# A change to a kernel

A Trainium2 kernel in raw Bass. Each change is traced through the code before it is run; then its result is given, and at the end why.

## The inputs

From the reference program:

~~~python
kernel_name = 'mk_macaron_d1_jaxref_r8_663ae5'
_drawn_inputs = setup_inputs
def setup_inputs(seed: int=0):
    np.random.seed(seed)
    _w = jnp.asarray
    def _L0_attn_setup():
        import jax, jax.numpy as jnp
        import numpy as np
        import math
        DIM_EMB = 128
        DIM_QK = 128
        DIM_V = 128
        NORM_FACT = 1.0 / math.sqrt(DIM_EMB)
        key = jax.random.key(seed)
        k0, k1, k2, k3 = jax.random.split(key, 4)
        x = jax.random.normal(k0, (4, 512, DIM_EMB), dtype=jnp.float32)
        s = 1.0 / math.sqrt(DIM_EMB)
        Wq = jax.random.uniform(k1, (DIM_QK, DIM_EMB), jnp.float32, -s, s)
        Wk = jax.random.uniform(k2, (DIM_QK, DIM_EMB), jnp.float32, -s, s)
        Wv = jax.random.uniform(k3, (DIM_V, DIM_EMB), jnp.float32, -s, s)
        return {'x': x, 'Wq': Wq, 'Wk': Wk, 'Wv': Wv}
    _L0_attn_in = _L0_attn_setup()
    def _L0_ffn_setup():
        import jax, jax.numpy as jnp
        import numpy as np
        TOP_K = 8
        key = jax.random.key(seed)
        ks = jax.random.split(key, 6)
        B, S, D, F, E = (2, 128, 128, 64, 64)
        x = jax.random.normal(ks[0], (B, S, D), dtype=jnp.float32)
        centroids = jax.random.normal(ks[1], (E, D), dtype=jnp.float32) * 0.05
        expert_biases = jnp.zeros((E,), dtype=jnp.float32)
        Ws_up = jax.random.normal(ks[2], (D, F), dtype=jnp.float32) / np.sqrt(D)
        Ws_down = jax.random.normal(ks[3], (F, D), dtype=jnp.float32) / np.sqrt(F)
        W_up = jax.random.normal(ks[4], (E, D, F), dtype=jnp.float32) / np.sqrt(D)
        W_down = jax.random.normal(ks[5], (E, F, D), dtype=jnp.float32) / np.sqrt(F)
        return {'x': x, 'centroids': centroids, 'expert_biases': expert_biases, 'Ws_up': Ws_up, 'Ws_down': Ws_down, 'W_up': W_up, 'W_down': W_down}
    _L0_ffn_in = _L0_ffn_setup()
    _d = {'L0_attn_x': _L0_attn_in['x'], 'L0_attn_Wq': _L0_attn_in['Wq'], 'L0_attn_Wk': _L0_attn_in['Wk'], 'L0_attn_Wv': _L0_attn_in['Wv'], 'L0_ffn_centroids': _L0_ffn_in['centroids'], 'L0_ffn_expert_biases': _L0_ffn_in['expert_biases'], 'L0_ffn_Ws_up': _L0_ffn_in['Ws_up'], 'L0_ffn_Ws_down': _L0_ffn_in['Ws_down'], 'L0_ffn_W_up': _L0_ffn_in['W_up'], 'L0_ffn_W_down': _L0_ffn_in['W_down']}
    _x0 = _d['L0_attn_x']
    _d['L0_attn_x'] = jax.random.normal(jax.random.fold_in(jax.random.key(seed), 1), (1, 2048, 128), dtype=_x0.dtype)
    del _x0
    return _d
def setup_inputs(seed=0):
    import zlib
    import numpy as np
    out = dict(_drawn_inputs(seed))
    spreads = {'L0_ffn_expert_biases': (0.0, 0.1)}
    factors = {}
    for name, (base, spread) in spreads.items():
        noise = np.random.default_rng([zlib.crc32(name.encode()), seed]).standard_normal(out[name].shape)
        drawn = base * np.exp(spread * noise) if base else spread * noise
        out[name] = jnp.asarray(drawn.astype(out[name].dtype))
    for name, factor in factors.items():
        out[name] = (out[name] * factor).astype(out[name].dtype)
    return out
~~~

## The kernel

This version passes the check below. Parts that the changes do not touch are left out, as marked.

~~~python
from contextlib import ExitStack
import concourse.bass as bass
from concourse import mybir
F32 = mybir.dt.float32
F32R = mybir.dt.float32r
ALU = mybir.AluOpType
ACT = mybir.ActivationFunctionType
AX = mybir.AxisListType.X
P = 128
CH = 512
TPC = CH // P
EPS = 1e-5
TOP = 8
LAG = 4
NS, NG, NGP = 3, 3, 5
NB = 5
FIRST_DMA = 5
GAP, EVERY = 12, 8
GT = 2
PRE = 8
LEAD = 2
T_XT, T_AFF = 12, 13
SHARE = (0, 0, 1, 7)
LOWEST = -3.4e38
TINY = 1e-15
def macaron_kernel(nc, x_d, wup_d, wdn_d, wsup_d, wsdn_d, cent_d, bias_d, wq_d, wk_d, wv_d, gates_d, out_d):
    T, D = x_d.shape
    E = cent_d.shape[1]
    F = wsup_d.shape[1]
    assert D == P and 2 * F == P and 2 * E == P and T % CH == 0
    NT = T // P
    NCH = T // CH
    PAIRS = E // 2
    UNITS = PAIRS + 1
    NQ = NT // GT
    GW = GT * P
    KB = T // CH
    NORM = 1.0 / float(D) ** 0.5
    NR = 4
    WP = 8
    PW = E * F // WP
    BY_PE = list(range(1, FIRST_DMA)) + list(range(FIRST_DMA + GAP, UNITS, EVERY))
    BY_DMA = [u for u in range(1, UNITS) if u not in BY_PE]
    ND, NP = len(BY_DMA), len(BY_PE)
    SP = 2
    x_v = x_d.rearrange("(t p) d -> p t d", p=P)
    out_v = out_d.rearrange("(t p) d -> p t d", p=P)
    with ExitStack() as ctx:
        def sb(name, shape, dt=F32, stack=ctx):
            return stack.enter_context(nc.sbuf_tensor(name, shape, dt))
        def sem(name):
            return ctx.enter_context(nc.semaphore(name))
        x = sb("x", [P, NT, D])
        ident = sb("ident", [P, P])
        spread = sb("spread", [P, E], F32R)
        wup = [sb("wup_hi", [P, E * F], F32R), sb("wup_lo", [P, E * F], F32R)]
        wdn = [sb("wdn_hi", [P, PAIRS, D], F32R), sb("wdn_lo", [P, PAIRS, D], F32R)]
        early = ctx.enter_context(ExitStack())
        xnT_b = [sb("xnT_hi_b", [P, 2, CH], F32R, early)]
        xn_b, cwT_b1 = sb("xn_b", [P, TPC, D], F32, early), sb("cwT_b1", [P, CH], F32R, early)
        xnT_b.append(sb("xnT_lo_b", [P, 2, CH], F32R, early))
        biased_b, aff_b = sb("biased_b", [P, TPC, E], F32, early), sb("aff_b", [P, TPC, E], F32, early)
        early.close()
# ... lines 64 to 66 left out
        SM = E + F + 3 * D
# ... lines 68 to 71 left out
        cen = [s[:, 0:E] for s in small]
        wsup = [s[:, E:E + F] for s in small]
        wq, wk, wv = ([s[:, E + F + i * D:E + F + (i + 1) * D] for s in small] for i in range(3))
        cwT_0 = sb("cwT_0", [P, CH], F32R)
        stat = sb("stat", [P, 2, TPC, 6])
        mv = sb("mv", [P, 2, TPC, 2])
        rs = sb("rs", [P, 2, 4, TPC])
        rec = sb("rec", [P, TPC, E])
        sil = sb("sil", [P, TPC, E])
        rest = sb("rest", [P, TPC, E])
        top = sb("top", [P, TPC, TOP])
        wsum = sb("wsum", [P, 2, TPC])
        cw2 = sb("cw2", [P, TPC, 2 * E])
        ffn = ctx.enter_context(ExitStack())
        sel = sb("sel", [P, NP, 2, F], F32R, ffn)
        gates = sb("gates", [E, CH], F32, ffn)
        wide = sb("wide", [P, NB, CH], F32, ffn)
        xnT_a = [sb("xnT_hi_a", [P, 2, CH], F32R, ffn), sb("xnT_lo_a", [P, 2, CH], F32R, ffn)]
        xn_a, cwT_a1 = sb("xn_a", [P, TPC, D], F32, ffn), sb("cwT_a1", [P, CH], F32R, ffn)
        biased_a, aff_a = sb("biased_a", [P, TPC, E], F32, ffn), sb("aff_a", [P, TPC, E], F32, ffn)
        silu = sb("silu", [P, NS, CH], F32, ffn)
        gated = sb("gated", [P, NG, CH], F32, ffn)
        with ExitStack() as first:
            raw = sb("raw", [P, NR, PW], F32, first)
# ... lines 96 to 100 left out
            rawd = sb("rawd", [F, D], F32, first)
        gpart = [sb("gpart_hi", [P, NGP, CH], F32R, ffn), sb("gpart_lo", [P, NGP, CH], F32R, ffn)]
        ffn.close()
        xnT, xn, cwT = [xnT_a, xnT_b], [xn_a, xn_b], [[cwT_0, cwT_a1], [cwT_0, cwT_b1]]
        biased, aff = [biased_a, biased_b], [aff_a, aff_b]
        pT = [sb("pT_hi", [P, 2, NT, GW], F32R), sb("pT_lo", [P, 2, NT, GW], F32R)]
        prow = sb("prow", [P, T])
# ... lines 108 to 111 left out
        oT = sb("oT", [P, GW])
        bank = [ctx.enter_context(nc.psum_tensor(f"bank{i}", [P, CH], F32)) for i in range(4)]
        lrow = ctx.enter_context(nc.psum_tensor("lrow", [P, 4 * CH], F32))
        hid = [lrow[:, 0:CH], lrow[:, CH:2 * CH]]
        gate = [lrow[:, 2 * CH:3 * CH], lrow[:, 3 * CH:4 * CH]]
        yacc = [bank[0], bank[1]]
        mp, mq = bank[2], bank[3]
        tb, ob = [bank[2], bank[3]], [bank[0], bank[1]]
# ... lines 120 to 128 left out
        s_sel = sem("sel_piece_made")
        s_gates, s_gout = sem("gates_copied"), sem("gates_stored")
        s_wide = [sem(f"gates_spread{i}") for i in range(NB)]
        s_hid, s_gate = sem("hidden_ready"), sem("gate_ready")
        s_silu, s_gated = sem("silu_done"), sem("gated_done")
        s_ghi, s_glo, s_glop = sem("gated_hi_done"), sem("gated_lo_done_dve"), sem("gated_lo_done_pool")
        s_down = sem("down_done")
        s_dve = sem("dve_step")
        p_st, p_rs, p_xn, p_xT, p_hi, p_lo = (sem("p_" + n) for n in ("stats", "rstd", "xn", "xT", "hi", "lo"))
        p_aff, p_affs, p_bias, p_max, p_sil, p_top, p_w, p_inv, p_cw, p_cwT, p_cwr = (
            sem("p_" + n) for n in ("aff", "aff_read", "biased", "max", "sil", "top", "w", "inv", "cw", "cwT", "cwT_read"))
# ... lines 140 to 142 left out
        a_l, a_mx, a_exp, a_t, a_thi, a_tlo = (sem("a_" + n) for n in ("logits", "max", "exp", "pT", "pT_hi", "pT_lo"))
        a_o, a_oc, a_oT, a_x = (sem("a_" + n) for n in ("o", "o_copied", "oT", "x"))
# ... lines 145 to 148 left out
        def proj_parts(c, k):
            return [(kT[h][:, c * CH:(c + 1) * CH], qT[h][:, c * CH:(c + 1) * CH],
                     v[h][:, c * TPC:(c + 1) * TPC, :].rearrange("p t d -> p (t d)"))[k] for h in range(2)]
        def pe_unit(R):
            return R // NP * UNITS + BY_PE[R % NP]
        def dma_unit(G):
            return G // ND * UNITS + BY_DMA[G % ND]
        def on_pool(u):
            return u % 2 == 1
        def lows(U, pool):
            units = [u for u in range(UNITS) if on_pool(u) == pool]
            return U // UNITS * len(units) + sum(u <= U % UNITS for u in units)
        def wait_low(eng, U):
            pool = on_pool(U % UNITS)
            eng.wait_ge(s_glop if pool else s_glo, lows(U, pool))
        def flat(t):
            return t[:, :, :].rearrange("p t d -> p (t d)")
        def low_part(eng, U):
            m = P if U % UNITS else F
            eng.wait_ge(s_ghi, U + 1)
            return eng.tensor_tensor(gpart[1][0:m, U % NGP, :], gated[0:m, U % NG, :],
                                     gpart[0][0:m, U % NGP, :].bitcast(F32), ALU.subtract)
        def piece(k, part):
            w = (wup[part], flat(wdn[part]))[k % 2]
            return w[:, (k // 2) * PW:(k // 2 + 1) * PW]
        block = ctx.enter_context(nc.Block())
        @block.sync
        def _(sp):
            def load_x(c):
                sp.dma_start(x[:, c * TPC:(c + 1) * TPC, :], x_v[:, c * TPC:(c + 1) * TPC, :]).then_inc(s_x[c], 16)
            load_x(0)
            for src, lo, n in ((cent_d, 0, E), (wsup_d, E, F), (wq_d, E + F, D),
                               (wk_d, E + F + D, D), (wv_d, E + F + 2 * D, D)):
                sp.dma_start(raws[:, lo:lo + n], src).then_inc(s_small, 16)
            sp.dma_start(rawd[:, :], wsdn_d).then_inc(s_small, 16)
            sp.dma_start(bias[:, :], bias_d.partition_broadcast(P)).then_inc(s_bias, 16)
            def load_piece(k):
                if k >= NR:
                    sp.wait_ge(s_w, k - NR + 1)
                src = (wup_d, wdn_d)[k % 2][:, (k // 2) * PW:(k // 2 + 1) * PW]
                sp.dma_start(raw[:, k % NR, :], src).then_inc(s_raw[k % NR], 16)
            for k in range(PRE + NR):
                if NR <= k < NR + NCH - 1:
                    load_x(k - NR + 1)
                load_piece(k)
            for n in range(2 * NCH):
                sp.wait_ge(s_gates, n + 1)
                sp.dma_start(gates_d[n], gates[:, :]).then_inc(s_gout, 16)
                sp.wait_ge(s_gout, 16 * (n + 1))
                for i, u in enumerate(BY_DMA):
                    G = n * ND + i
                    if n == 0 and NB <= i < NB + 2 * WP - PRE - NR:
                        load_piece(PRE + NR + i - NB)
                    if G >= NB:
                        sp.wait_ge(s_gated, dma_unit(G - NB) + 1)
                    for e in range(2):
                        sp.dma_start(wide[e * F:(e + 1) * F, G % NB, :], gates_d[n, 2 * u - 2 + e, :].partition_broadcast(F)
                                     ).then_inc(s_wide[G % NB], 16)
            for c in range(NCH):
                sp.wait_ge(e_x, NCH + c + 1)
                sp.dma_start(out_v[:, c * TPC:(c + 1) * TPC, :], x[:, c * TPC:(c + 1) * TPC, :]).then_inc(s_out, 16)
            sp.wait_ge(s_out, 16 * NCH)
        @block.gpsimd
        def _(pool):
            steps = [0]
            def link(ins):
                steps[0] += 1
                ins.then_inc(s_pool, 1)
                pool.wait_ge(s_pool, steps[0])
            def rstd(k, n, stats, done):
                pool.wait_ge(stats, n + 1)
                ve, y = (rs[:, k, i, :] for i in range(2))
                link(nc.gpsimd.tensor_scalar(ve, mv[:, k, :, 1], EPS, None, ALU.add))
                nc.gpsimd.tensor_tensor(y, ve, mhalf[:, :], ALU.pow).then_inc(done, 1)
            def piece_lo(k):
                pool.wait_ge(s_whi, k + 1)
                nc.gpsimd.tensor_tensor(piece(k, 1), raw[:, k % NR, :], piece(k, 0).bitcast(F32), ALU.subtract).then_inc(s_w, 1)
            def weights(n):
                pool.wait_ge(p_sil, n + 1)
                pool.wait_ge(p_top, n + 1)
                link(nc.gpsimd.tensor_tensor(rec[:, :, :], rec[:, :, :], sil[:, :, :], ALU.mult))
                nc.gpsimd.tensor_tensor(rec[:, :, :], rec[:, :, :], rest[:, :, :], ALU.mult).then_inc(p_w, 1)
            def normed_weights(n):
                pool.wait_ge(p_inv, n + 1)
                inv = wsum[:, 1, :].unsqueeze(2).to_broadcast([P, TPC, E])
                nc.gpsimd.tensor_tensor(rest[:, :, :].bitcast(F32R), rec[:, :, :], inv, ALU.mult)
                link(nc.gpsimd.tensor_tensor(cw2[:, :, 0:E], rec[:, :, :], inv, ALU.mult))
                nc.gpsimd.tensor_tensor(cw2[:, :, E:2 * E], cw2[:, :, 0:E], rest[:, :, :], ALU.subtract).then_inc(p_cw, 1)
            link(nc.gpsimd.memset(ident[:, :], 0.0))
            nc.gpsimd.affine_select(out=ident[:, :], in_=ident[:, :], compare_op=ALU.not_equal, fill=1.0,
                                    base=0, pattern=[[-1, P]], channel_multiplier=1).then_inc(s_id, 1)
            link(nc.gpsimd.memset(mhalf[:, :], -0.5))
            for f in range(2):
                for c in range(NCH):
# ... lines 243 to 248 left out
                    for u in range(UNITS):
                        if on_pool(u):
                            low_part(nc.gpsimd, n * UNITS + u).then_inc(s_glop, 1)
                        if n == 0 and u % 2 == 0 and PRE + u // 2 < 2 * WP:
                            piece_lo(PRE + u // 2)
                        if c + 1 < NCH:
                            if u == 4:
                                rstd(0, n + 1, p_st, p_rs)
                            if u == 22:
                                weights(n + 1)
                            if u == 25:
                                normed_weights(n + 1)
                        if f == 0 and c and u == 14:
                            rstd(1, c - 1, e_st, e_rs)
# ... lines 263 to 265 left out
        def _(act):
            def silu_unit(u, n):
                U = n * UNITS + u
                m = P if u else F
                act.wait_ge(s_hid, U + 1)
                if U >= NS:
                    act.wait_ge(s_gated, U - NS + 1)
                nc.scalar.activation(silu[0:m, U % NS, :], hid[U % 2][0:m, :], ACT.Silu).then_inc(s_silu, 1)
            def hi_unit(u, n):
                U = n * UNITS + u
                m = P if u else F
                act.wait_ge(s_gated, U + 1)
                if U >= NGP:
                    act.wait_ge(s_down, U - NGP + 1)
                nc.scalar.copy(gpart[0][0:m, U % NGP, :], gated[0:m, U % NG, :]).then_inc(s_ghi, 1)
            def pro_hi(n):
                act.wait_ge(p_xT, n + 1)
                nc.scalar.copy(xnT[n // NCH][0][:, n % 2, :], mp[:, :]).then_inc(p_hi, 1)
            def pro_sil(n):
                act.wait_ge(p_affs, n + 1)
                nc.scalar.activation(sil[:, :, :], aff[n // NCH][:, :, :], ACT.Silu).then_inc(p_sil, 1)
            def pro_cwT(n):
                act.wait_ge(p_cwT, n + 1)
                nc.scalar.copy(cwT[n // NCH][n % 2][:, :], mp[:, :]).then_inc(p_cwr, 1)
                if n:
                    act.wait_ge(s_gout, 16 * n)
                nc.scalar.copy(gates[:, :], mp[0:E, :]).then_inc(s_gates, 1)
            def epi_y(n):
                act.wait_ge(s_down, (n + 1) * UNITS)
                if n:
                    act.wait_ge(e_yT, n)
                nc.scalar.mul(yT[:, :], yacc[n % 2][:, :], 0.5).then_inc(e_y, 1)
            def epi_hi(c):
                act.wait_ge(e_xT, c + 1)
                nc.scalar.copy(x2T[0][:, :], mq[:, :]).then_inc(e_hi, 1)
            def epi_proj_hi(c, k):
                act.wait_ge(e_pr, 3 * c + k + 1)
                nc.scalar.copy(proj_parts(c, k)[0], proj_bank(c, k)).then_inc(e_prhi, 1)
            def piece_hi(k):
                act.wait_ge(s_raw[k % NR], 16 * (k // NR + 1))
                nc.scalar.copy(piece(k, 0), raw[:, k % NR, :]).then_inc(s_whi, 1)
            def make_sel(k):
                run = FIRST_DMA - 1
                at, src = ((slice(0, run), slice(0, run)), (slice(run, NP), slice(BY_PE[run] - 1, PAIRS, EVERY)))[k]
                cols = spread[:, :].bitcast(F32).rearrange("p (i e) -> p i e", e=2)[:, src, :]
                nc.scalar.copy(sel[:, at, :, :], cols.unsqueeze(3).to_broadcast([P, at.stop - at.start, 2, F])).then_inc(s_sel, 1)
            act.wait_ge(s_small, 16 * 6)
            nc.scalar.copy(small[0][:, :], raws[:, :]).then_inc(s_wh, 1)
            nc.scalar.copy(wsdn[0][:, :], rawd[:, :]).then_inc(s_wh, 1)
            act.wait_ge(s_spread, 1)
            make_sel(0)
            for f in range(2):
                for c in range(NCH):
                    n = f * NCH + c
                    if c == 0:
                        if f == 0:
# ... lines 322 to 327 left out
                                piece_hi(k)
                            for u in range(LEAD):
                                silu_unit(u, n)
                            for k in range(1, SP):
                                make_sel(k)
                            pro_cwT(n)
                    for u in range(UNITS):
                        if c or u >= LEAD:
# ... lines 336 to 338 left out
                        if u or c:
                            hi_unit(*((u - 1, n) if u else (UNITS - 1, n - 1)))
                        if c + 1 < NCH:
                            if u == 12:
                                pro_hi(n + 1)
                            if u == 18:
                                pro_sil(n + 1)
                            if u == 31:
                                pro_cwT(n + 1)
                        if c:
                            if u == 5:
# ... lines 350 to 364 left out
                if f == 0:
# ... lines 366 to 378 left out
                    def o_copy(g):
                        act.wait_ge(a_o, g + 1)
                        if g:
                            act.wait_ge(a_oT, g)
                        nc.scalar.copy(oT[:, :], ob[g % 2][:, 0:GW]).then_inc(a_oc, 1)
# ... lines 384 to 397 left out
                            epi_proj_hi(NCH - 1, 2)
                    pro_sil(NCH)
                    o_copy(NQ - 2)
                    for k in range(SP):
                        make_sel(k)
                    o_copy(NQ - 1)
                    for u in range(LEAD):
                        silu_unit(u, NCH)
                    pro_cwT(NCH)
        @block.vector
        def _(dve):
            steps = [0]
            def link(ins):
                steps[0] += 1
                ins.then_inc(s_dve, 1)
                dve.wait_ge(s_dve, steps[0])
            def gate_unit(u, n):
                U = n * UNITS + u
                dve.wait_ge(s_silu, U + 1)
                if U >= NG:
                    dve.wait_ge(s_ghi, U - NG + 1)
                    wait_low(dve, U - NG)
                if u == 0:
                    nc.vector.tensor_copy(gated[0:F, U % NG, :], silu[0:F, U % NS, :]).then_inc(s_gated, 1)
                    return
                if u in BY_DMA:
                    G = n * ND + BY_DMA.index(u)
                    dve.wait_ge(s_wide[G % NB], 32 * (G // NB + 1))
                    g = wide[:, G % NB, :]
                else:
                    R = n * NP + BY_PE.index(u)
                    dve.wait_ge(s_gate, R + 1)
                    g = gate[R % 2]
                nc.vector.tensor_tensor(gated[:, U % NG, :], silu[:, U % NS, :], g, ALU.mult).then_inc(s_gated, 1)
            def lo_unit(u, n):
                if not on_pool(u):
                    low_part(nc.vector, n * UNITS + u).then_inc(s_glo, 1)
            def raw_stats(k, c, tiles):
                for i in tiles:
                    ins = nc.vector.bn_stats(stat[:, k, i, :], x[:, c * TPC + i, :])
                return ins
            def stats(k, c, done, tiles=range(TPC)):
                link(raw_stats(k, c, tiles))
                for i in range(TPC):
                    ins = nc.vector.bn_aggr(mv[:, k, i, :], stat[:, k, i, :])
                ins.then_inc(done, 1)
            def normed(k, n, c, dst, ready, done, tiles=range(TPC)):
                if 0 in tiles:
                    dve.wait_ge(ready, n + 1)
                    ve, y, t, r = (rs[:, k, i, :] for i in range(4))
                    link(nc.vector.tensor_tensor(t, y, ve, ALU.mult))
                    link(nc.vector.scalar_tensor_tensor(out=t, in0=t, scalar=-0.5, in1=y, op0=ALU.mult, op1=ALU.mult))
                    link(nc.vector.scalar_tensor_tensor(out=r, in0=t, scalar=1.5, in1=y, op0=ALU.add, op1=ALU.mult))
                for i in tiles:
                    nc.vector.tensor_scalar(dst[:, i, :], x[:, c * TPC + i, :], mv[:, k, i, 0:1],
                                            rs[:, k, 3, i:i + 1], ALU.subtract, ALU.mult).then_inc(done, 1)
            def pro_lo(n):
                dve.wait_ge(p_hi, n + 1)
                hi, lo = (a[:, n % 2, :] for a in xnT[n // NCH])
                nc.vector.tensor_tensor(lo, mp[:, :], hi.bitcast(F32), ALU.subtract).then_inc(p_lo, 1)
            def bc(ap):
                return ap.unsqueeze(1).to_broadcast([P, TPC, E])
            def pro_aff(n, step):
                f = n // NCH
                ps = mp[:, 0:TPC * E].rearrange("p (t e) -> p t e", e=E)
                if step == 0:
                    dve.wait_ge(p_aff, n + 1)
                    link(nc.vector.tensor_scalar(rec[:, :, :], ps, 0.0, 2 * TINY, ALU.is_ge, ALU.mult))
                    nc.vector.scalar_tensor_tensor(out=aff[f][:, :, :], in0=ps, scalar=TINY, in1=rec[:, :, :],
                                                   op0=ALU.subtract, op1=ALU.add).then_inc(p_affs, 1)
                else:
                    nc.vector.tensor_tensor(biased[f][:, :, :], ps, bc(bias[:, :]), ALU.add).then_inc(p_bias, 1)
            def pro_top(n, step):
                b = biased[n // NCH]
                if step == 0:
                    dve.wait_ge(p_affs, n + 1)
                    nc.vector.reciprocal(rec[:, :, :], aff[n // NCH][:, :, :])
                if step == 1:
                    dve.wait_ge(p_bias, n + 1)
                    for i in range(TPC):
                        ins = nc.vector.max(top[:, i, :], b[:, i, :])
                    ins.then_inc(p_max, 1)
                if step == 2:
                    dve.wait_ge(p_max, n + 1)
                    for i in range(TPC):
                        ins = nc.vector.match_replace(rest[:, i, :], top[:, i, :], b[:, i, :], LOWEST)
                    link(ins)
                    nc.vector.tensor_tensor(rest[:, :, :], rest[:, :, :], b[:, :, :], ALU.not_equal).then_inc(p_top, 1)
# ... lines 486 to 496 left out
            def pro_sum(n):
                dve.wait_ge(p_w, n + 1)
                link(nc.vector.tensor_reduce(wsum[:, 0, :], rec[:, :, :], AX, ALU.add))
                link(nc.vector.tensor_scalar(wsum[:, 0, :], wsum[:, 0, :], 1e-8, None, ALU.add))
                nc.vector.reciprocal(wsum[:, 1, :], wsum[:, 0, :]).then_inc(p_inv, 1)
# ... lines 502 to 505 left out
            def epi_lo(c):
                dve.wait_ge(e_hi, c + 1)
                nc.vector.tensor_tensor(x2T[1][:, :], mq[:, :], x2T[0][:, :].bitcast(F32), ALU.subtract).then_inc(e_lo, 1)
# ... lines 509 to 512 left out
            def epi_stats(c):
                dve.wait_ge(e_x, c + 1)
                stats(1, c, e_st)
            def max_bank(t, j):
                dve.wait_ge(a_l, KB * t + j + 1)
                return nc.vector.reduce_max(pmax[:, j:j + 1], lrow[:, j * CH:(j + 1) * CH], AX)
# ... lines 519 to 526 left out
            for f in range(2):
                for c in range(NCH):
# ... lines 529 to 543 left out
                    for u in range(UNITS):
# ... lines 545 to 547 left out
                        if c + 1 < NCH:
# ... lines 549 to 551 left out
                                raw_stats(0, c + 1, (0, 1))
                            if u == 2:
                                stats(0, c + 1, p_st, (2, 3))
                            if u == 6:
                                normed(0, n + 1, c + 1, xn[f], p_rs, p_xn, (0, 1))
                            if u == 8:
                                normed(0, n + 1, c + 1, xn[f], p_rs, p_xn, (2, 3))
                            if u == 12:
                                pro_lo(n + 1)
                            if u == 15:
                                pro_aff(n + 1, 0)
                            if u == 16:
                                pro_aff(n + 1, 1)
                            if u == 18:
                                pro_top(n + 1, 0)
                            if u == 20:
                                pro_top(n + 1, 1)
                            if u == 22:
                                pro_top(n + 1, 2)
                            if u == 24:
                                pro_sum(n + 1)
                        if c:
                            if u == 9:
# ... lines 575 to 603 left out
                if f == 0:
# ... lines 605 to 651 left out
                    add_o(NQ - 1)
                    dve.wait_ge(a_x, NQ)
        @block.tensor
        def _(pe):
            def product(out, a, b):
                nc.tensor.matmul(out, a[0], b[1], start=True, stop=False)
                nc.tensor.matmul(out, a[1], b[0], start=False, stop=False)
                return nc.tensor.matmul(out, a[0], b[0], start=False, stop=True)
            def up(u, n):
                U = n * UNITS + u
                if n == 0 and u and (u - 1) % (PAIRS // WP) == 0:
                    pe.wait_ge(s_w, 2 * ((u - 1) // (PAIRS // WP)) + 1)
                if U >= 2:
                    pe.wait_ge(s_silu, U - 1)
                w = [a[:, (u - 1) * P:u * P] for a in wup] if u else wsup
                product(hid[U % 2][0:P if u else F, :], w, [a[:, n % 2, :] for a in xnT[n // NCH]]).then_inc(s_hid, 1)
            def spread_gate(u, n):
                if u in BY_PE:
                    i = BY_PE.index(u)
                    R = n * NP + i
                    if R >= 2:
                        pe.wait_ge(s_gated, pe_unit(R - 2) + 1)
                    if n % NCH == 0 and i in (0, FIRST_DMA - 1):
                        pe.wait_ge(s_sel, n // NCH * SP + (1 if i == 0 else 2))
                    one = sel[:, i, :, :].rearrange("p e f -> p (e f)")
                    nc.tensor.matmul(gate[R % 2], one, cwT[n // NCH][n % 2][:, :], start=True, stop=True).then_inc(s_gate, 1)
            def down(u, n):
                U = n * UNITS + u
                m = P if u else F
                if n == 0 and u and (u - 1) % (PAIRS // WP) == 0:
                    pe.wait_ge(s_w, 2 * ((u - 1) // (PAIRS // WP)) + 2)
                if u == 0 and n % NCH >= 2:
                    pe.wait_ge(e_y, n - 1)
                wait_low(pe, U)
                w = [a[:, u - 1, :] for a in wdn] if u else [a[:, :] for a in wsdn]
                g = [a[0:m, U % NGP, :] for a in gpart]
                y = yacc[n % 2][:, :]
                nc.tensor.matmul(y, w[0], g[1], start=(u == 0), stop=False)
                nc.tensor.matmul(y, w[1], g[0], start=False, stop=False)
                nc.tensor.matmul(y, w[0], g[0], start=False, stop=(u == UNITS - 1)).then_inc(s_down, 1)
            def turn(src, ps, done):
                for i in range(TPC):
                    ins = nc.tensor.transpose(ps[:, i * P:(i + 1) * P], src[:, i * P:(i + 1) * P], ident[:, :])
                ins.then_inc(done, 1)
            def turn_tiles(src, ps, ready, n, done):
# ... lines 697 to 699 left out
                ins.then_inc(done, 1)
            def pro_xT(n):
                if n:
                    pe.wait_ge(s_gates, n)
                turn_tiles(xn[n // NCH], mp, p_xn, n, p_xT)
            def pro_aff(n):
                pe.wait_ge(p_lo, n + 1)
                for i in range(TPC):
                    ins = product(mp[:, i * E:(i + 1) * E], [a[:, n % 2, i * P:(i + 1) * P] for a in xnT[n // NCH]], cen)
                ins.then_inc(p_aff, 1)
            def pro_cw(n):
                pe.wait_ge(p_cw, n + 1)
                turn(flat(cw2), mp, p_cwT)
            def epi_yT(n):
                pe.wait_ge(e_y, n + 1)
                if 0 < n <= NCH:
                    pe.wait_ge(e_prlo, 3 * n - 2 if n == NCH - 1 else 3 * n)
                elif n:
                    pe.wait_ge(e_x, n)
                turn(yT, mq, e_yT)
            def epi_xT(c):
                turn_tiles(xn2, mq, e_xn, c, e_xT)
# ... lines 722 to 739 left out
            for f in range(2):
                for c in range(NCH):
# ... lines 742 to 746 left out
                        for u in range(LEAD):
                            up(u, n)
                        pro_cw(n)
                    pe.wait_ge(p_cwr, n + 1)
                    for u in range(UNITS):
                        if c or u >= LEAD:
                            up(u, n)
# ... lines 754 to 756 left out
                        elif c:
                            down(UNITS - LAG + u, n - 1)
                        if c + 1 < NCH:
                            if u == 11:
                                pro_xT(n + 1)
                            if u == 14:
                                pro_aff(n + 1)
                            if u == 30:
                                pro_cw(n + 1)
                        if c:
                            if u == 8:
# ... lines 768 to 853 left out
def kernel(L0_attn_x, L0_attn_Wq, L0_attn_Wk, L0_attn_Wv, L0_ffn_centroids, L0_ffn_expert_biases,
# ... lines 855 to 861 left out
    e, _, f = w_up.shape
# ... lines 863 to 876 left out
    args = [nc.dram_tensor("in_" + n, a.shape, mybir.dt.from_np(a.dtype), kind="ExternalInput").ap() for n, a in arrays.items()]
    gates = nc.dram_tensor("gates_dram", (2 * (b * s // CH), e, CH), F32, kind="Internal").ap()
    out = nc.dram_tensor("out_dram", (b * s, d), F32, kind="ExternalOutput").ap()
# ... lines 880 to 883 left out
~~~

## The check

Each version is built for the chip and then run in the instruction-level simulator with its race detector on. The run must end, and the outputs must be finite and agree with the reference within bounds. A version can fail by a data race, a semaphore race, a deadlock, NaN or inf, wrong values, a read of memory that it has not written, or a refusal by the build. The simulator fills memory that was never written with NaN and refuses most reads of bytes that still belong to an earlier tile.

## Change 1, to the kernel above

~~~diff
--- before.py
+++ after.py
@@ -1,3 +1,4 @@
+import itertools
 from contextlib import ExitStack
 import concourse.bass as bass
 from concourse import mybir
@@ -12,10 +13,11 @@
 EPS = 1e-5
 TOP = 8
 LAG = 4
-NS, NG, NGP = 3, 3, 5
-NB = 5
-FIRST_DMA = 5
-GAP, EVERY = 12, 8
+NG, NGP = 3, 5
+NH = 4
+NB = 6
+EARLY = 4
+STORE = 30
 GT = 2
 PRE = 8
 LEAD = 2
@@ -39,10 +41,6 @@
     NR = 4
     WP = 8
     PW = E * F // WP
-    BY_PE = list(range(1, FIRST_DMA)) + list(range(FIRST_DMA + GAP, UNITS, EVERY))
-    BY_DMA = [u for u in range(1, UNITS) if u not in BY_PE]
-    ND, NP = len(BY_DMA), len(BY_PE)
-    SP = 2
     x_v = x_d.rearrange("(t p) d -> p t d", p=P)
     out_v = out_d.rearrange("(t p) d -> p t d", p=P)
     with ExitStack() as ctx:
@@ -57,7 +55,7 @@
         wdn = [sb("wdn_hi", [P, PAIRS, D], F32R), sb("wdn_lo", [P, PAIRS, D], F32R)]
         early = ctx.enter_context(ExitStack())
         xnT_b = [sb("xnT_hi_b", [P, 2, CH], F32R, early)]
-        xn_b, cwT_b1 = sb("xn_b", [P, TPC, D], F32, early), sb("cwT_b1", [P, CH], F32R, early)
+        xn_b, _ = sb("xn_b", [P, TPC, D], F32, early), sb("gap_b", [P, CH], F32, early)
         xnT_b.append(sb("xnT_lo_b", [P, 2, CH], F32R, early))
         biased_b, aff_b = sb("biased_b", [P, TPC, E], F32, early), sb("aff_b", [P, TPC, E], F32, early)
         early.close()
@@ -72,7 +70,7 @@
         cen = [s[:, 0:E] for s in small]
         wsup = [s[:, E:E + F] for s in small]
         wq, wk, wv = ([s[:, E + F + i * D:E + F + (i + 1) * D] for s in small] for i in range(3))
-        cwT_0 = sb("cwT_0", [P, CH], F32R)
+        cwT = sb("cwT", [P, CH], F32R)
         stat = sb("stat", [P, 2, TPC, 6])
         mv = sb("mv", [P, 2, TPC, 2])
         rs = sb("rs", [P, 2, 4, TPC])
@@ -83,13 +81,12 @@
         wsum = sb("wsum", [P, 2, TPC])
         cw2 = sb("cw2", [P, TPC, 2 * E])
         ffn = ctx.enter_context(ExitStack())
-        sel = sb("sel", [P, NP, 2, F], F32R, ffn)
+        sel = sb("sel", [P, EARLY, 2, F], F32R, ffn)
         gates = sb("gates", [E, CH], F32, ffn)
         wide = sb("wide", [P, NB, CH], F32, ffn)
         xnT_a = [sb("xnT_hi_a", [P, 2, CH], F32R, ffn), sb("xnT_lo_a", [P, 2, CH], F32R, ffn)]
-        xn_a, cwT_a1 = sb("xn_a", [P, TPC, D], F32, ffn), sb("cwT_a1", [P, CH], F32R, ffn)
+        xn_a = sb("xn_a", [P, TPC, D], F32, ffn)
         biased_a, aff_a = sb("biased_a", [P, TPC, E], F32, ffn), sb("aff_a", [P, TPC, E], F32, ffn)
-        silu = sb("silu", [P, NS, CH], F32, ffn)
         gated = sb("gated", [P, NG, CH], F32, ffn)
         with ExitStack() as first:
             raw = sb("raw", [P, NR, PW], F32, first)
@@ -101,7 +98,7 @@
             rawd = sb("rawd", [F, D], F32, first)
         gpart = [sb("gpart_hi", [P, NGP, CH], F32R, ffn), sb("gpart_lo", [P, NGP, CH], F32R, ffn)]
         ffn.close()
-        xnT, xn, cwT = [xnT_a, xnT_b], [xn_a, xn_b], [[cwT_0, cwT_a1], [cwT_0, cwT_b1]]
+        xnT, xn = [xnT_a, xnT_b], [xn_a, xn_b]
         biased, aff = [biased_a, biased_b], [aff_a, aff_b]
         pT = [sb("pT_hi", [P, 2, NT, GW], F32R), sb("pT_lo", [P, 2, NT, GW], F32R)]
         prow = sb("prow", [P, T])
@@ -112,8 +109,8 @@
         oT = sb("oT", [P, GW])
         bank = [ctx.enter_context(nc.psum_tensor(f"bank{i}", [P, CH], F32)) for i in range(4)]
         lrow = ctx.enter_context(nc.psum_tensor("lrow", [P, 4 * CH], F32))
-        hid = [lrow[:, 0:CH], lrow[:, CH:2 * CH]]
-        gate = [lrow[:, 2 * CH:3 * CH], lrow[:, 3 * CH:4 * CH]]
+        hid = [lrow[:, i * CH:(i + 1) * CH] for i in range(NH)]
+        gate = [bank[3][:, :], bank[1][:, :]]
         yacc = [bank[0], bank[1]]
         mp, mq = bank[2], bank[3]
         tb, ob = [bank[2], bank[3]], [bank[0], bank[1]]
@@ -149,12 +146,19 @@
         def proj_parts(c, k):
             return [(kT[h][:, c * CH:(c + 1) * CH], qT[h][:, c * CH:(c + 1) * CH],
                      v[h][:, c * TPC:(c + 1) * TPC, :].rearrange("p t d -> p (t d)"))[k] for h in range(2)]
-        def pe_unit(R):
-            return R // NP * UNITS + BY_PE[R % NP]
-        def dma_unit(G):
-            return G // ND * UNITS + BY_DMA[G % ND]
+        def early_unit(u, n):
+            return n % NCH == 0 and 1 <= u <= EARLY
+        def nth_gated(u, n):
+            return n * PAIRS + u
+        def nth_spread(u, n):
+            return n // NCH * EARLY + u - 1
+        def landed(u, n):
+            slot, last = (nth_gated(u, n) - 1) % NB, nth_gated(u, n) - 1
+            return sum(not early_unit(w % PAIRS + 1, w // PAIRS) for w in range(slot, last + 1, NB))
+        def slot_of(u, n):
+            return (nth_gated(u, n) - 1) % NB
         def on_pool(u):
-            return u % 2 == 1
+            return u % 3 != 0
         def lows(U, pool):
             units = [u for u in range(UNITS) if on_pool(u) == pool]
             return U // UNITS * len(units) + sum(u <= U % UNITS for u in units)
@@ -163,11 +167,20 @@
             eng.wait_ge(s_glop if pool else s_glo, lows(U, pool))
         def flat(t):
             return t[:, :, :].rearrange("p t d -> p (t d)")
+        def gated_at(U):
+            if on_pool(U % UNITS):
+                return gated[:, (lows(U, True) - 1) % NG, :]
+            return hid[U % NH]
         def low_part(eng, U):
             m = P if U % UNITS else F
             eng.wait_ge(s_ghi, U + 1)
-            return eng.tensor_tensor(gpart[1][0:m, U % NGP, :], gated[0:m, U % NG, :],
+            return eng.tensor_tensor(gpart[1][0:m, U % NGP, :], gated_at(U)[0:m, :],
                                      gpart[0][0:m, U % NGP, :].bitcast(F32), ALU.subtract)
+        def wait_hid_free(eng, U):
+            if on_pool(U % UNITS):
+                eng.wait_ge(s_gated, nth_gated(U % UNITS, U // UNITS))
+            else:
+                wait_low(eng, U)
         def piece(k, part):
             w = (wup[part], flat(wdn[part]))[k % 2]
             return w[:, (k // 2) * PW:(k // 2 + 1) * PW]
@@ -191,19 +204,29 @@
                 if NR <= k < NR + NCH - 1:
                     load_x(k - NR + 1)
                 load_piece(k)
-            for n in range(2 * NCH):
+            def store_gates(n):
                 sp.wait_ge(s_gates, n + 1)
                 sp.dma_start(gates_d[n], gates[:, :]).then_inc(s_gout, 16)
+            pieces = iter(range(PRE + NR, 2 * WP))
+            for n in range(2 * NCH):
+                if n % NCH == 0:
+                    store_gates(n)
                 sp.wait_ge(s_gout, 16 * (n + 1))
-                for i, u in enumerate(BY_DMA):
-                    G = n * ND + i
-                    if n == 0 and NB <= i < NB + 2 * WP - PRE - NR:
-                        load_piece(PRE + NR + i - NB)
-                    if G >= NB:
-                        sp.wait_ge(s_gated, dma_unit(G - NB) + 1)
+                for u in range(1, UNITS):
+                    if early_unit(u, n):
+                        continue
+                    w = nth_gated(u, n)
+                    if n == 0 and w > NB + EARLY:
+                        for k in itertools.islice(pieces, 1):
+                            load_piece(k)
+                    if u == STORE and n % NCH != NCH - 1:
+                        store_gates(n + 1)
+                    if w > NB:
+                        sp.wait_ge(s_gated, w - NB)
                     for e in range(2):
-                        sp.dma_start(wide[e * F:(e + 1) * F, G % NB, :], gates_d[n, 2 * u - 2 + e, :].partition_broadcast(F)
-                                     ).then_inc(s_wide[G % NB], 16)
+                        sp.dma_start(wide[e * F:(e + 1) * F, slot_of(u, n), :],
+                                     gates_d[n, 2 * u - 2 + e, :].partition_broadcast(F)
+                                     ).then_inc(s_wide[slot_of(u, n)], 16)
             for c in range(NCH):
                 sp.wait_ge(e_x, NCH + c + 1)
                 sp.dma_start(out_v[:, c * TPC:(c + 1) * TPC, :], x[:, c * TPC:(c + 1) * TPC, :]).then_inc(s_out, 16)
@@ -231,9 +254,7 @@
             def normed_weights(n):
                 pool.wait_ge(p_inv, n + 1)
                 inv = wsum[:, 1, :].unsqueeze(2).to_broadcast([P, TPC, E])
-                nc.gpsimd.tensor_tensor(rest[:, :, :].bitcast(F32R), rec[:, :, :], inv, ALU.mult)
-                link(nc.gpsimd.tensor_tensor(cw2[:, :, 0:E], rec[:, :, :], inv, ALU.mult))
-                nc.gpsimd.tensor_tensor(cw2[:, :, E:2 * E], cw2[:, :, 0:E], rest[:, :, :], ALU.subtract).then_inc(p_cw, 1)
+                nc.gpsimd.tensor_tensor(cw2[:, :, 0:E], rec[:, :, :], inv, ALU.mult).then_inc(p_cw, 1)
             link(nc.gpsimd.memset(ident[:, :], 0.0))
             nc.gpsimd.affine_select(out=ident[:, :], in_=ident[:, :], compare_op=ALU.not_equal, fill=1.0,
                                     base=0, pattern=[[-1, P]], channel_multiplier=1).then_inc(s_id, 1)
@@ -252,11 +273,11 @@
                         if n == 0 and u % 2 == 0 and PRE + u // 2 < 2 * WP:
                             piece_lo(PRE + u // 2)
                         if c + 1 < NCH:
-                            if u == 4:
+                            if u == 3:
                                 rstd(0, n + 1, p_st, p_rs)
-                            if u == 22:
+                            if u == 18:
                                 weights(n + 1)
-                            if u == 25:
+                            if u == 21:
                                 normed_weights(n + 1)
                         if f == 0 and c and u == 14:
                             rstd(1, c - 1, e_st, e_rs)
@@ -268,16 +289,22 @@
                 U = n * UNITS + u
                 m = P if u else F
                 act.wait_ge(s_hid, U + 1)
-                if U >= NS:
-                    act.wait_ge(s_gated, U - NS + 1)
-                nc.scalar.activation(silu[0:m, U % NS, :], hid[U % 2][0:m, :], ACT.Silu).then_inc(s_silu, 1)
+                dst = hid[U % NH]
+                if early_unit(u, n):
+                    if nth_gated(u, n) > NB:
+                        act.wait_ge(s_gated, nth_gated(u, n) - NB)
+                    dst = wide[:, slot_of(u, n), :]
+                nc.scalar.activation(dst[0:m, :], hid[U % NH][0:m, :], ACT.Silu).then_inc(s_silu, 1)
             def hi_unit(u, n):
                 U = n * UNITS + u
                 m = P if u else F
-                act.wait_ge(s_gated, U + 1)
+                if u:
+                    act.wait_ge(s_gated, nth_gated(u, n))
+                else:
+                    act.wait_ge(s_silu, U + 1)
                 if U >= NGP:
                     act.wait_ge(s_down, U - NGP + 1)
-                nc.scalar.copy(gpart[0][0:m, U % NGP, :], gated[0:m, U % NG, :]).then_inc(s_ghi, 1)
+                nc.scalar.copy(gpart[0][0:m, U % NGP, :], gated_at(U)[0:m, :]).then_inc(s_ghi, 1)
             def pro_hi(n):
                 act.wait_ge(p_xT, n + 1)
                 nc.scalar.copy(xnT[n // NCH][0][:, n % 2, :], mp[:, :]).then_inc(p_hi, 1)
@@ -286,7 +313,8 @@
                 nc.scalar.activation(sil[:, :, :], aff[n // NCH][:, :, :], ACT.Silu).then_inc(p_sil, 1)
             def pro_cwT(n):
                 act.wait_ge(p_cwT, n + 1)
-                nc.scalar.copy(cwT[n // NCH][n % 2][:, :], mp[:, :]).then_inc(p_cwr, 1)
+                if n % NCH == 0:
+                    nc.scalar.copy(cwT[:, :], mp[:, :]).then_inc(p_cwr, 1)
                 if n:
                     act.wait_ge(s_gout, 16 * n)
                 nc.scalar.copy(gates[:, :], mp[0:E, :]).then_inc(s_gates, 1)
@@ -304,16 +332,14 @@
             def piece_hi(k):
                 act.wait_ge(s_raw[k % NR], 16 * (k // NR + 1))
                 nc.scalar.copy(piece(k, 0), raw[:, k % NR, :]).then_inc(s_whi, 1)
-            def make_sel(k):
-                run = FIRST_DMA - 1
-                at, src = ((slice(0, run), slice(0, run)), (slice(run, NP), slice(BY_PE[run] - 1, PAIRS, EVERY)))[k]
-                cols = spread[:, :].bitcast(F32).rearrange("p (i e) -> p i e", e=2)[:, src, :]
-                nc.scalar.copy(sel[:, at, :, :], cols.unsqueeze(3).to_broadcast([P, at.stop - at.start, 2, F])).then_inc(s_sel, 1)
+            def make_sel():
+                cols = spread[:, 0:2 * EARLY].bitcast(F32).rearrange("p (i e) -> p i e", e=2)
+                nc.scalar.copy(sel[:, :, :, :], cols.unsqueeze(3).to_broadcast([P, EARLY, 2, F])).then_inc(s_sel, 1)
             act.wait_ge(s_small, 16 * 6)
             nc.scalar.copy(small[0][:, :], raws[:, :]).then_inc(s_wh, 1)
             nc.scalar.copy(wsdn[0][:, :], rawd[:, :]).then_inc(s_wh, 1)
             act.wait_ge(s_spread, 1)
-            make_sel(0)
+            make_sel()
             for f in range(2):
                 for c in range(NCH):
                     n = f * NCH + c
@@ -328,8 +354,6 @@
                                 piece_hi(k)
                             for u in range(LEAD):
                                 silu_unit(u, n)
-                            for k in range(1, SP):
-                                make_sel(k)
                             pro_cwT(n)
                     for u in range(UNITS):
                         if c or u >= LEAD:
@@ -339,11 +363,11 @@
                         if u or c:
                             hi_unit(*((u - 1, n) if u else (UNITS - 1, n - 1)))
                         if c + 1 < NCH:
-                            if u == 12:
+                            if u == 9:
                                 pro_hi(n + 1)
-                            if u == 18:
+                            if u == 15:
                                 pro_sil(n + 1)
-                            if u == 31:
+                            if u == 25:
                                 pro_cwT(n + 1)
                         if c:
                             if u == 5:
@@ -398,8 +422,7 @@
                             epi_proj_hi(NCH - 1, 2)
                     pro_sil(NCH)
                     o_copy(NQ - 2)
-                    for k in range(SP):
-                        make_sel(k)
+                    make_sel()
                     o_copy(NQ - 1)
                     for u in range(LEAD):
                         silu_unit(u, NCH)
@@ -413,22 +436,19 @@
                 dve.wait_ge(s_dve, steps[0])
             def gate_unit(u, n):
                 U = n * UNITS + u
+                if u == 0:
+                    return
                 dve.wait_ge(s_silu, U + 1)
-                if U >= NG:
-                    dve.wait_ge(s_ghi, U - NG + 1)
-                    wait_low(dve, U - NG)
-                if u == 0:
-                    nc.vector.tensor_copy(gated[0:F, U % NG, :], silu[0:F, U % NS, :]).then_inc(s_gated, 1)
-                    return
-                if u in BY_DMA:
-                    G = n * ND + BY_DMA.index(u)
-                    dve.wait_ge(s_wide[G % NB], 32 * (G // NB + 1))
-                    g = wide[:, G % NB, :]
+                if on_pool(u) and lows(U, True) > NG:
+                    dve.wait_ge(s_glop, lows(U, True) - NG)
+                g = wide[:, slot_of(u, n), :]
+                if early_unit(u, n):
+                    dve.wait_ge(s_gate, nth_spread(u, n) + 1)
+                    a, b = g, gate[(u + 1) % 2]
                 else:
-                    R = n * NP + BY_PE.index(u)
-                    dve.wait_ge(s_gate, R + 1)
-                    g = gate[R % 2]
-                nc.vector.tensor_tensor(gated[:, U % NG, :], silu[:, U % NS, :], g, ALU.mult).then_inc(s_gated, 1)
+                    dve.wait_ge(s_wide[slot_of(u, n)], 32 * landed(u, n))
+                    a, b = hid[U % NH], g
+                nc.vector.tensor_tensor(gated_at(U), a, b, ALU.mult).then_inc(s_gated, 1)
             def lo_unit(u, n):
                 if not on_pool(u):
                     low_part(nc.vector, n * UNITS + u).then_inc(s_glo, 1)
@@ -552,23 +572,23 @@
                                 raw_stats(0, c + 1, (0, 1))
                             if u == 2:
                                 stats(0, c + 1, p_st, (2, 3))
+                            if u == 5:
+                                normed(0, n + 1, c + 1, xn[f], p_rs, p_xn, (0, 1))
                             if u == 6:
-                                normed(0, n + 1, c + 1, xn[f], p_rs, p_xn, (0, 1))
-                            if u == 8:
                                 normed(0, n + 1, c + 1, xn[f], p_rs, p_xn, (2, 3))
+                            if u == 9:
+                                pro_lo(n + 1)
                             if u == 12:
-                                pro_lo(n + 1)
+                                pro_aff(n + 1, 0)
+                            if u == 13:
+                                pro_aff(n + 1, 1)
+                            if u == 14:
+                                pro_top(n + 1, 0)
                             if u == 15:
-                                pro_aff(n + 1, 0)
-                            if u == 16:
-                                pro_aff(n + 1, 1)
-                            if u == 18:
-                                pro_top(n + 1, 0)
+                                pro_top(n + 1, 1)
+                            if u == 17:
+                                pro_top(n + 1, 2)
                             if u == 20:
-                                pro_top(n + 1, 1)
-                            if u == 22:
-                                pro_top(n + 1, 2)
-                            if u == 24:
                                 pro_sum(n + 1)
                         if c:
                             if u == 9:
@@ -661,20 +681,22 @@
                 U = n * UNITS + u
                 if n == 0 and u and (u - 1) % (PAIRS // WP) == 0:
                     pe.wait_ge(s_w, 2 * ((u - 1) // (PAIRS // WP)) + 1)
-                if U >= 2:
-                    pe.wait_ge(s_silu, U - 1)
+                if U >= NH:
+                    wait_hid_free(pe, U - NH)
                 w = [a[:, (u - 1) * P:u * P] for a in wup] if u else wsup
-                product(hid[U % 2][0:P if u else F, :], w, [a[:, n % 2, :] for a in xnT[n // NCH]]).then_inc(s_hid, 1)
+                product(hid[U % NH][0:P if u else F, :], w, [a[:, n % 2, :] for a in xnT[n // NCH]]).then_inc(s_hid, 1)
             def spread_gate(u, n):
-                if u in BY_PE:
-                    i = BY_PE.index(u)
-                    R = n * NP + i
-                    if R >= 2:
-                        pe.wait_ge(s_gated, pe_unit(R - 2) + 1)
-                    if n % NCH == 0 and i in (0, FIRST_DMA - 1):
-                        pe.wait_ge(s_sel, n // NCH * SP + (1 if i == 0 else 2))
-                    one = sel[:, i, :, :].rearrange("p e f -> p (e f)")
-                    nc.tensor.matmul(gate[R % 2], one, cwT[n // NCH][n % 2][:, :], start=True, stop=True).then_inc(s_gate, 1)
+                if early_unit(u, n):
+                    if u > 2:
+                        pe.wait_ge(s_gated, nth_gated(u - 2, n))
+                    if u == 1:
+                        pe.wait_ge(s_sel, n // NCH + 1)
+                        if n:
+                            pe.wait_ge(a_tlo, 4 * NT)
+                    if u == 2 and n:
+                        pe.wait_ge(a_x, NQ)
+                    one = sel[:, u - 1, :, :].rearrange("p e f -> p (e f)")
+                    nc.tensor.matmul(gate[(u + 1) % 2], one, cwT[:, :], start=True, stop=True).then_inc(s_gate, 1)
             def down(u, n):
                 U = n * UNITS + u
                 m = P if u else F
@@ -709,7 +731,12 @@
                 ins.then_inc(p_aff, 1)
             def pro_cw(n):
                 pe.wait_ge(p_cw, n + 1)
-                turn(flat(cw2), mp, p_cwT)
+                if n % NCH == 0:
+                    turn(flat(cw2), mp, p_cwT)
+                else:
+                    for i in range(TPC):
+                        ins = nc.tensor.transpose(mp[0:E, i * P:(i + 1) * P], cw2[:, i, 0:E], ident[:, :])
+                    ins.then_inc(p_cwT, 1)
             def epi_yT(n):
                 pe.wait_ge(e_y, n + 1)
                 if 0 < n <= NCH:
@@ -747,7 +774,8 @@
                         for u in range(LEAD):
                             up(u, n)
                         pro_cw(n)
-                    pe.wait_ge(p_cwr, n + 1)
+                    if c == 0:
+                        pe.wait_ge(p_cwr, f + 1)
                     for u in range(UNITS):
                         if c or u >= LEAD:
                             up(u, n)
@@ -757,11 +785,11 @@
                         elif c:
                             down(UNITS - LAG + u, n - 1)
                         if c + 1 < NCH:
+                            if u == 8:
+                                pro_xT(n + 1)
                             if u == 11:
-                                pro_xT(n + 1)
-                            if u == 14:
                                 pro_aff(n + 1)
-                            if u == 30:
+                            if u == 24:
                                 pro_cw(n + 1)
                         if c:
                             if u == 8:
~~~

### Trace

1. The diff in order.
 - Constants: NS and the BY_PE/BY_DMA lists go. NH=4, NB=6, EARLY=4 and STORE=30 arrive.
 - SBUF: `cwT_b1` becomes `gap_b`; `cwT_a1` and `silu` go; one `cwT` remains; `sel` shrinks and `wide` grows.
 - PSUM: `hid` takes all four `lrow` banks; `gate` is `bank[3]`, `bank[1]`.
 - Helpers: new counts for `s_gated`, `s_gate`, `s_wide`; `on_pool` becomes `u % 3 != 0`; `gated_at` and `wait_hid_free` are new.
 - SP: gates stored at u=30, piece loads moved.
 - Pool: the low half of `cw2` is no longer written in `normed_weights`; steps move.
 - ACT: silu in place in `hid`, or into `wide` for early units; `cwT` copied at n=0 and n=4 only.
 - DVE: new operands, no unit 0 copy, earlier steps.
 - PE: new waits in `up` and `spread_gate`, a half-width `pro_cw`, fewer `p_cwr` waits.

2. Numbers: NCH=4, PAIRS=32, UNITS=33, NQ=8, NT=16. FFN bytes per partition, old: sel 3072, gates 2048, wide 10240, xnT 8192, xn+cwT 4096, biased/aff 2048, silu 6144, gated 6144, gpart 20480. New: sel 2048, wide 12288, xn 2048, no silu. These buffers shrink from 62464 to 55296, so no space pressure. `gap_b` has the bytes of `cwT_b1`, so the other b buffers keep their addresses. Lines 96 to 100 are left out.

3. `s_gated` now skips unit 0. `nth_gated(u,n)=32n+u`: n=0 gives 1..32, n=1 u=1 gives 33, n=7 u=32 gives 256. DVE increments once per u≥1, so the counts agree. `hi_unit` for u=0 waits on `s_silu` instead and reads `hid`, which unit 0's silu wrote on 64 rows.

4. Does the pool touch PSUM? `gated_at` gives SBUF `gated` for u%3≠0 and `hid` otherwise; only DVE runs `low_part` on the latter. Unit 0 is DVE's. DVE products take `hid` with `wide`, or `wide` with `gate`: one PSUM tensor input each, which the Trainium skill's PSUM page allows. Outputs to PSUM are F32. Legal.

5. Ring `gated`: pool units 1,2,4,5,7 take slots 0,1,2,0,1. Unit 5 has lows 4 and waits `s_glop >= 1`, unit 1's low. That low waited for its hi, so both readers are done.

6. Ring `hid`: `up(U)` waits for U-4. Unit 4 waits for unit 0's low by DVE, hence for ACT's hi. Unit 5 waits `s_gated >= 1`; unit 1's silu read precedes its product. Unit 7 waits low of 3, whose product overwrote `hid[3]`. Last, U=263 waits for U=259, n=7 u=28, pool: `s_gated >= 252`. Could DVE sit in `gate_unit(u)` while PE awaits a low that DVE has yet to issue? Lines 545 to 547 are left out, but the old `gate_unit` waited for low U-3 first, so in the passing kernel DVE issues low U-3 before gate U. Those lines are unchanged, so low U-4 is issued earlier and no cycle forms.

7. `wide` and `s_wide`: n=0 early units use slots 0..3 by ACT; w=5,6 use slots 4,5 with landed 1, wait 32. w=7 uses slot 0; SP waits `s_gated >= 1`; landed counts only index 6, so 32. w=13: landed 2, 64. At n=4 early indices 128..131 take slots 2..5; silu waits `s_gated >= 123..126`, the previous users. w=135 returns to slot 2 after `s_gated >= 129`. Each slot has two DMAs, 32 in all, and a slot's next pair is issued only after the consumer waited for the full value, so the shared-semaphore hazard of the Trainium skill's DMA page does not arise.

8. Attention alias: silu of unit 1 at n=4 writes `wide` slot 2 over `pT_hi`. It follows `o_copy(NQ-1)`, which waits `a_o >= 8`, after the last products from pT. `make_sel()` runs earlier, after `a_o >= 7`; `sel` is bytes 0..2047, inside g%2=0's half (16384 bytes), while g=7 uses the other half. Clear.

9. Gates order: store 0 and store 4 come at the chunk's start; stores 1,2,3,5,6,7 at u=30. ACT's `pro_cwT(n+1)` at u=25 waits `s_gout >= 16(n+1)`, already awaited by SP at the start of n. SP at u=30 waits `s_gates >= n+2`; DMAs through u=29 are already issued, enough for DVE and ACT to reach u=25. Chunk n+1 waits 16(n+2). `cwT` is read only by early units.

10. Pieces 12..15 load before w=11..14. Piece 12 needs `s_w >= 9` (pool u=0), and SP has only needed `s_gated >= 4`. Piece 15 needs `s_w >= 12` (pool u=6) and `s_gated >= 7`. PE first needs the seventh weight pair at unit 25. No cycle visible; ACT's placement is partly left out.

11. DVE stats stays at 2; moved steps: pool rstd 3, DVE normed 5 and 6, PE xT 8, ACT hi 9, DVE lo 9, PE aff 11, DVE aff 12 and 13, ACT sil 15, DVE top 14, 15, 17, pool weights 18, DVE sum 20, pool normed 21, PE cw 24, ACT cwT 25. Each producer is at the same or an earlier unit. At u=9 DVE waits for ACT's u=9, which needs `up(9)`; PE does not need DVE's u=9 for that. `mp` is rewritten by `pro_xT` only after `s_gates >= n`.

12. Gate banks: at n=0 bank 3 precedes any `mq` epilogue; bank 1 is first accumulated at n=1, whose low waits follow DVE's n=0 reads. At n=4, u=1 waits `a_tlo >= 64`; 256 transposes at four per bank make 64. u=2 waits `a_x >= 8`, an increment DVE awaits before its f=1 loop. u=3,4 wait for the product of u-2. `turn_o`, `turn_lo` and `proj_bank` are left out, so their banks are not confirmed. DVE's `s_gate` values are 1..4 and 5..8, as produced.

13. Does `cw2[:, :, E:2E]` still get written before `turn(flat(cw2), ...)`? The full turn now runs only at n=0 and n=4. The printed pool calls to `normed_weights(n + 1)` give only n with c>0, where the new transpose reads `0:E` alone: input [128,64], output [64,128], which `gates` copies. The writer for c=0 is in left-out lines (`first_weights`), untouched. No printed line shows a missing write. The removed write of `rest` had only the removed subtraction as reader.

14. No fault follows from the printed lines. The riskiest new access is the early gate product in `bank[3]` and `bank[1]` at n=4, closed by `pe.wait_ge(a_tlo, 4 * NT)` and `pe.wait_ge(a_x, NQ)`; next is the in-place `hid` ring, closed by `wait_hid_free`. The residual risk is the hidden writer of the low half of `cw2` and the hidden bank choices. The forecast is a pass.

Verdict before the run: it passes the check (chance of passing: 80 in 100).

### Result

The version passed the check. It also gave the right result on a Trainium2 chip.

## Why change 1 passed

A near version failed with a data race:

~~~text
PsumBankConflict: PSUM bank conflict (core 0): PE WRITE(bank1) and the earlier DVE READ(bank1) both use PSUM bank 1, partitions 0-31, and nothing orders them: the earlier instruction is DVE instruction #609 and engine PE is only synchronized with DVE instructions through #599.
[cut]
~~~

From that version to this one:

~~~diff
--- before.py
+++ after.py
@@ -445,5 +445,5 @@
                 if early_unit(u, n):
                     dve.wait_ge(s_gate, nth_spread(u, n) + 1)
-                    a, b = g, gate[u % 2]
+                    a, b = g, gate[(u + 1) % 2]
                 else:
                     dve.wait_ge(s_wide[slot_of(u, n)], 32 * landed(u, n))
@@ -697,5 +697,5 @@
                         pe.wait_ge(a_x, NQ)
                     one = sel[:, u - 1, :, :].rearrange("p e f -> p (e f)")
-                    nc.tensor.matmul(gate[u % 2], one, cwT[:, :], start=True, stop=True).then_inc(s_gate, 1)
+                    nc.tensor.matmul(gate[(u + 1) % 2], one, cwT[:, :], start=True, stop=True).then_inc(s_gate, 1)
             def down(u, n):
                 U = n * UNITS + u
~~~

The tightest place is the first early spread product of chunk 4, issued just after attention. With `gate[(u + 1) % 2]`, unit 1 writes `gate[0]`, which is `bank[3]`, and unit 2 writes `bank[1]`. Attention used both: `tb` is banks 2 and 3, `ob` is banks 0 and 1, and the last group, 7, falls on `ob[1]`, `bank[1]`. Each first write has its own wait: `pe.wait_ge(a_tlo, 4 * NT)` (64) at unit 1 for `bank[3]`, and `pe.wait_ge(a_x, NQ)` (8) at unit 2 for `bank[1]`. Units 3 and 4 wait for the product of unit u-2.

The near version used `gate[u % 2]`, so unit 1 wrote `bank[1]` before PE reached the `a_x` wait. The message reports a PE write and an earlier DVE read of bank 1, with PE synchronized only through #599 and the read at #609. It does not name the source lines. Likely the read is in the left-out `add_o(NQ - 1)`, whose end DVE itself awaits with `dve.wait_ge(a_x, NQ)`.

The deciding rule is that two engines' accesses to one PSUM bank and quadrant must be ordered. The Trainium skill's PSUM page says so, and the message enforces it. That page says the chip raises `PSUM_COLLISION` if the two overlap in time; the near version on the chip is not run.

The trace in hindsight. Step 12 decided it: it gave each bank its own wait, `a_tlo` for `bank[3]` at unit 1 and `a_x` for `bank[1]` at unit 2, and step 14 ranked that access riskiest. Steps 12 and 13 rested on left-out code, the bank choices of `turn_o` and `turn_lo` and the writer of `cw2[:, :, E:2E]` for chunks 0 and 4. Steps 2, 6 and 10 also met left-out lines. The pass settles these doubts for the simulator. The separate chip run gave the right result too.

To carry over. When scratch products move onto PSUM banks that an earlier phase used, pair each bank's first new write with the wait that covers that bank's last reader. Swapping the bank parity without moving the waits breaks the pairing.
